# A change to a kernel

A Trainium2 kernel in raw Bass for eight cores. Each change is traced through the code before it is run; then its result is given, and at the end why.

## The inputs

From the reference program:

~~~python
kernel_name = 'mk_xattn_ffn_d2_seqx_r4_0f377d'
~~~

The reference program's inputs, by name, type and shape, before any split over the cores:

~~~text
x: float32 [2, 512, 1024]
ctx_4096: float32 [2, 1024, 1024]
mask_1x1xSxS2_ff0: float32 [1, 1, 512, 1024]
L0_xattn_x1_scale: float32 [1]
L0_xattn_x1_zp: float32 [1]
L0_xattn_x2_scale: float32 [1]
L0_xattn_x2_zp: float32 [1]
L0_ffn_W_base: float32 [1024, 1024]
L0_ffn_b_base: float32 [1024]
L0_ffn_W_router: float32 [8, 1024]
L0_ffn_lora_A: float32 [8, 16, 1024]
L0_ffn_lora_B: float32 [8, 1024, 16]
L1_xattn_q_proj_w: float32 [4096, 1024]
L1_xattn_k_proj_w: float32 [1024, 1024]
L1_xattn_v_proj_w: float32 [1024, 1024]
L1_xattn_o_proj_w: float32 [1024, 4096]
L1_xattn_q_norm_w: float32 [128]
L1_xattn_k_norm_w: float32 [128]
L1_ffn_A_w: float32 [512, 1024]
L1_ffn_B_w: float32 [1024, 512]
L1_ffn_Wq_w: float32 [16, 1024]
L1_ffn_keys: float32 [64, 16]
~~~

## The kernel

This version passes the check below. Parts that the changes do not touch are left out, as marked.

~~~python
from contextlib import ExitStack
import concourse.bass as bass
from concourse import mybir
F32 = mybir.dt.float32
F16 = mybir.dt.float16
I32 = mybir.dt.int32
BF16 = mybir.dt.bfloat16
ALU = mybir.AluOpType
ACT = mybir.ActivationFunctionType
NCORES = 8
P = 128
B = 2
S = 512
D = 1024
KV = 1024
KC = D // P
KT = KV // P
QT = S // P
NH, NG = 32, 8
HG = NH // NG
W512 = 512
# ... lines 22 to 24 left out
NX, XR, RD = 64, 8, 16
BOT = NX * XR
BC = BOT // P
BLK = KC * W512
PIECES = 4
PIECE = BLK // PIECES
SMALL = KC * RA
LN_EPS = 1e-5
RMS_EPS = 1e-5
WSC = 64.0
IWSC = 1.0 / WSC
# ... lines 36 to 41 left out
SCALING_TWO = 2.0
PASSES = ((0, 0), (0, 1), (1, 0))
# ... lines 44 to 50 left out
UNIT_BANKS = 3
STARTS = 4
FIRST_HALVES = (("ct", 0, 0), ("w", 0, 0), ("ct", 1, 0), ("w", 0, 1), ("ct", 2, 0), ("w", 1, 0), ("w", 1, 1),
                ("ct", 0, 1), ("w", 2, 0), ("w", 2, 1), ("ct", 1, 1), ("ct", 2, 1), ("w", 3, 0), ("w", 3, 1))
WARM_UP, FILL = 30, 3
LAST_UNIT = {(k, b): u for u, (k, b, _) in enumerate(UNITS)}
W_BASE, W_K, W_V, W_Q, W_O, W_A, W_B = 0, 2, 4, 6, 14, 22, 23
ITEMS = [("V0", W_V, 0), ("V1", W_V + 1, 1), ("S", None, None), ("B0", W_BASE, 2), ("B1", W_BASE + 1, 0), ("K0", W_K, 2),
# ... lines 59 to 75 stand in the diff
CTX_EARLY = 4
ROWS_AFTER = {2: (0,), 3: (1,), 4: (2,), 5: (3,), 6: (4,), 7: (5,), 8: (6, 7)}
SPLIT_AFTER = {3: (4,), 4: (5,), 5: (6,), 6: (7,), 7: (8,), 8: (9,), 9: (10, 11), 10: (12, 13), 11: (14, 15), 12: (16, 17),
# ... lines 79 to 94 stand in the diff
DIVIDED_BY_DVE = [t % HG == HG - 1 and t != 2 * HG - 1 for t in range(NH)]
SINGLE = 3 * HG
SCORE_AFTER = {32: 0, 33: 1, 34: 2}
EXP_AFTER = {u + 1: t for u, t in SCORE_AFTER.items()}
LATE_CHUNKS = {0: ((NU - 3, 0, 6),), 1: ((NU - 3, 6, 8), (NU - 2, 0, 4)), 2: ((NU - 2, 4, 8), (NU - 1, 0, 2)), 3: ((NU - 1, 2, 8),)}
LATE_READ = {2: NU - 3, 3: NU - 2, 4: NU - 1}
LATE_TURN = {0: len(NORMED) - 4, 3: len(NORMED) - 3, 4: len(NORMED) - 2, 5: len(NORMED) - 1}
LATE_TURNED = {1: len(NORMED) - 4, 4: len(NORMED) - 3, 8: len(NORMED) - 2, 9: len(NORMED) - 1}
ROUTER_WITH = 3 * HG + 1
ONE_TURN = 18
C1_TURN, PRODUCT, H2_TURN, LOW, BASE1, LORA, H3_TURN = 5, 10, 12, 13, 14, 15, 17
class Links:
    def __init__(self, eng, sem):
        self.eng, self.sem, self.n = eng, sem, 0
    def mark(self, ins):
        self.n += 1
        ins.then_inc(self.sem, 1)
    def wait(self):
        self.eng.wait_ge(self.sem, self.n)
    def __call__(self, ins):
        self.mark(ins)
        self.wait()
def first_rsqrt(nc, v, y):
    return nc.vector.tensor_scalar(y.bitcast(I32), v.bitcast(I32), -0.5, RSQRT_BITS, ALU.mult, ALU.add)
def rsqrt(nc, link, v, y, s):
    link(first_rsqrt(nc, v, y))
    for _ in range(3):
        link(nc.vector.scalar_tensor_tensor(s, y, -0.5, y, ALU.mult, ALU.mult))
        link(nc.vector.tensor_tensor(s, s, v, ALU.mult))
        link(nc.vector.scalar_tensor_tensor(y, s, 1.5, y, ALU.add, ALU.mult))
def build(nc, x, ctx_kn, ctx_t, mask, quant, wblk, wra, lora_b, bias, normw, wqr, keys_t, out):
    with ExitStack() as mem:
        def sem(name):
            return mem.enter_context(nc.semaphore(name))
# ... lines 129 to 157 left out
        ot = [[h_mem[:, b * W512:(b + 1) * W512].bitcast(F16)[:, l * W512:(l + 1) * W512] for l in range(2)]
# ... lines 159 to 163 left out
        ident = sb("ident", [P, P], F32)
# ... lines 165 to 190 left out
        sc2 = sb("sc2", [P, 4], F32)
# ... lines 192 to 194 left out
        sco, rep2a, rep2b, ex2, gt = (c_mem[:, 4 * BOT + 2 * NX * i:4 * BOT + 2 * NX * (i + 1)].bitcast(F32)
                                      for i in range(5))
        zg = c_mem[:, 0:2 * BOT].bitcast(F32)
        zt = [c_mem[:, (2 + l) * BOT:(3 + l) * BOT].rearrange("p (k n) -> p k n", k=BC) for l in range(2)]
        psum = mem.enter_context(nc.psum_tensor("psum", [P, 8, W512], F32))
        bank = [psum[:, i, :] for i in range(8)]
        col_bank, prod_bank, low_bank = [bank[3], bank[4]], [bank[5], bank[6]], bank[7]
        c1_turned_bank = bank[5].bitcast(BF16).rearrange("p (k n) -> p k n", k=KT)
        turn_bank, share_bank = [bank[3], bank[4]], [bank[7], bank[2]]
        def value_bank(g, half=0):
# ... lines 205 to 207 left out
        def normed_bank(m):
            if m >= len(NORMED) - 2:
                return bank[len(NORMED) - 1 - m]
            return bank[7] if m >= ONE_TURN else bank[3 + m % 2]
        h4_bank, rq_bank, z_bank, zt_bank, y_bank = [bank[0], bank[1]], bank[6], [bank[3], bank[4]], bank[5], [bank[0], bank[1]]
        mean_bank = bank[4][:, 0:1]
# ... lines 214 to 217 left out
        norm_in = sem("norm_in")
        const_in, const_set, x_in, bias_in, mask_in, router_in = (
            sem(n) for n in ("const_in", "const_set", "x_in", "bias_in", "mask_in", "router_in"))
        w_in = [sem(f"w_in{r}") for r in range(RING_W)]
        w_hi, w_lo = sem("w_hi"), sem("w_lo")
        half_in = {(kind, n, half): sem(f"{kind}_start{n}_{half}") for kind, n, half in FIRST_HALVES}
        start_hi, start_lo = sem("start_hi"), sem("start_lo")
        ct_in = [sem(f"ct_in{r}") for r in range(RING_T)]
        ct_hi, ct_lo = sem("ct_hi"), sem("ct_lo")
        cn_in = [sem(f"cn_in{r}") for r in range(RING_N)]
        c_lin, c_round, c2_done, c2_summed = sem("c_lin"), sem("c_round"), sem("c2_done"), sem("c2_summed")
        qc_done, v_links, gate = sem("qc_done"), sem("v_links"), sem("gate")
        unit_done, unit_used = sem("unit_done"), sem("unit_used")
        v_hi, sq_done = sem("v_hi"), sem("sq_done")
        turned, t_hi, t_lo = sem("turned"), sem("t_hi"), sem("t_lo")
        h_done = sem("h_done")
        x_lin, x_round, c1_done, c1_turned, c1_copied = (
            sem(n) for n in ("x_lin", "x_round", "c1_done", "c1_turned", "c1_copied"))
        prod_done = sem("prod_done")
        h_turned, h_hi, h_lo = sem("h_turned"), sem("h_hi"), sem("h_lo")
        low_done, exp_ask, exp_done = sem("low_done"), sem("exp_ask"), sem("exp_done")
        hg_done, hg_turned, hg_hi, hg_lo = sem("hg_done"), sem("hg_turned"), sem("hg_hi"), sem("hg_lo")
        half_done, base_done = sem("half_done"), sem("base_done")
        scored, masked, exped, recip = (sem(n) for n in ("scored", "masked", "exped", "recip"))
# ... lines 242 to 248 stand in the diff
        z_turned, z_hi, z_lo = sem("z_turned"), sem("z_hi"), sem("z_lo")
        y_done, y_added, out_sent = sem("y_done"), sem("y_added"), sem("out_sent")
        mean_lo, mean_done, sq_summed, root_links = sem("mean_lo"), sem("mean_done"), sem("sq_summed"), sem("root_links")
        def columns(q):
            return SMALL if q == FIRST["S"] else PIECE
        def staged(q):
            return stage[:, q % RING_W, 0:columns(q)]
        def parts(q, l):
            item, c = SPLITS[q]
            if ITEMS[item][0] == "S":
                return small[l][:, c * SMALL:c * SMALL + columns(q)]
            return w_slot[ITEMS[item][2]][l][:, c * PIECE:(c + 1) * PIECE]
        def blocks(name, k):
            slot = next(s for n, _, s in ITEMS if n == name)
# ... lines 263 to 265 left out
        def start_columns(half):
            return slice(half * PIECE // 2, (half + 1) * PIECE // 2)
        def loads_before(n, ring, starts):
            return n // ring + (n % ring >= starts)
        def lo_wait(eng, q):
            eng.wait_ge(w_lo, q + 1)
        def split_wait(eng, name):
            n = [item for item, _, _ in ITEMS].index(name)
            lo_wait(eng, SPLITS.index((n, PIECES - 1)))
        def slot_free(eng, name):
            if name in ("V0", "V1", "B0", "S"):
# ... lines 277 to 281 left out
            elif name == "A":
                eng.wait_ge(scored, TILES // 2)
            elif name == "B":
                eng.wait_ge(o_done, NG // 2)
            elif name[0] == "O" and int(name[1]) >= 2:
                eng.wait_ge(share_done, 2 * (int(name[1]) - 1))
            else:
                before = {"B1": ("V", 0), "Q1": ("V", 1), "Q2": ("Q", 0), "Q3": ("Q", 1), "K1": ("Q", 2), "Q4": ("K", 0),
                          "Q5": ("Q", 3), "Q6": ("Q", 4), "Q7": ("Q", 6), "O0": ("K", 1), "O1": ("Q", 7)}[name]
                eng.wait_ge(unit_done, LAST_UNIT[before] + 1)
        def small_views():
            wra_s = [w[:, 0:SMALL].rearrange("p (k n) -> p k n", k=KC) for w in small]
            return wra_s, [w[:, SMALL:] for w in small]
        def value_columns(g, half):
# ... lines 296 to 305 stand in the diff
            @block.sync
            def _(sp):
                def load_w(q):
                    item, c = SPLITS[q]
                    name, blk, _ = ITEMS[item]
                    if q >= RING_W:
                        lo_wait(sp, q - RING_W)
                    if name == "S":
# ... lines 314 to 325 left out
                for kind, n, half in FIRST_HALVES:
                    cols = start_columns(half)
                    if kind == "ct":
                        sp.dma_start(ct_f[n][:, cols], ctx_t[n, :, cols]).then_inc(half_in[kind, n, half], 16)
                    else:
                        first = n * PIECE + half * PIECE // 2
                        sp.dma_start(staged(n)[:, cols], wblk[ITEMS[0][1], :, first:first + PIECE // 2])\
# ... lines 333 to 356 left out
                for i, (n, cols) in enumerate(LAST_PIECES):
                    sp.wait_ge(y_added, i + 1)
                    sp.dma_start(out[:, n * W512 + cols.start:n * W512 + cols.stop], x_half(n)[:, cols]).then_inc(out_sent, 16)
                sp.wait_ge(out_sent, 16 * len(LAST_PIECES))
            @block.gpsimd
            def _(pool):
                nc.gpsimd.memset(ident[:, :], 0.0).then_inc(const_set, 1)
# ... lines 364 to 371 left out
            def _(act):
                def high(q):
                    item, c = SPLITS[q]
                    if c == 0:
                        slot_free(act, ITEMS[item][0])
                    act.wait_ge(w_in[q % RING_W], 16 * loads_before(q, RING_W, STARTS))
                    if ITEMS[item][0] == "O7":
                        nc.scalar.activation(parts(q, 0), staged(q), ACT.Copy, scale=WSC,
                                             accum_out=w_sum[:, c:c + 1]).then_inc(w_hi, 1)
                    else:
                        nc.scalar.activation(parts(q, 0), staged(q), ACT.Copy, scale=WSC).then_inc(w_hi, 1)
# ... lines 383 to 392 left out
                def split_turned(n, banks):
                    for c in range(2):
                        act.wait_ge(h_turned, 2 * n + c + 1)
# ... lines 396 to 407 left out
                def unit(u):
# ... lines 409 to 419 left out
                    for j in range(HG):
                        ins = nc.scalar.activation(junk[:, j * P:(j + 1) * P], bank[u % UNIT_BANKS][:, j * P:(j + 1) * P],
                                                   ACT.Square, accum_out=ss[:, m % 2, 0, j:j + 1])
                    ins.then_inc(sq_done, 1)
                    if m and u < NU - LATE:
                        turned_high(m - 1)
                def between(u):
# ... lines 427 to 430 left out
                    if u == 2:
                        act.wait_ge(h_done, 1)
# ... lines 433 to 457 left out
                def value_high(g, half=0):
                    act.wait_ge(o_done, g + half + 1)
                    if g >= 2:
                        act.wait_ge(share_done, 2 * (g - 1))
                    cols = value_columns(g, half)
                    nc.scalar.activation(ot[g % 2][0][:, cols], value_bank(g, half)[:, cols], ACT.Copy).then_inc(o_hi, 1)
# ... lines 464 to 467 left out
                for kind, n, half in FIRST_HALVES:
                    cols = start_columns(half)
# ... lines 470 to 473 left out
                    else:
                        nc.scalar.activation(parts(n, 0)[:, cols], staged(n)[:, cols], ACT.Copy, scale=WSC)\
                            .then_inc(w_hi if half else start_hi, 1)
                for t in range(RING_T, CTX_EARLY):
                    ctx_high(t)
                for u in range(NU - LATE):
# ... lines 480 to 485 left out
                    for q in SPLIT_AFTER.get(u, ()):
                        high(q)
                for t in range(TILES):
                    g, i = t // HG, t % HG
# ... lines 490 to 503 left out
                                             turn_bank[c].rearrange("p (k n) -> p k n", k=4), ACT.Copy).then_inc(p_hi, 1)
                    if t == TILES - 1:
                        value_high(NG - 1, 0)
                    if t in LATE_READ:
                        unit(LATE_READ[t])
                    if t in LATE_TURNED:
# ... lines 510 to 520 stand in the diff
                                         accum_out=sq_sum[:, c:c + 1]).then_inc(sq_summed, 1)
                split_turned(2, h4_bank)
                for c in range(2):
                    square_sum(c)
                act.wait_ge(rq_done, 1)
                nc.scalar.activation(rq[:, :], rq_bank[0:RD, 0:P], ACT.Copy, scale=IWSC).then_inc(rq_copied, 1)
                act.wait_ge(exp2_ask, 1)
                nc.scalar.activation(ex2, sco, ACT.Exp, scale=st[:, 19:20], bias=sc2[:, 0:1]).then_inc(exp2_done, 1)
# ... lines 529 to 532 left out
            def _(dve):
                link = Links(dve, v_links)
                def low(q):
                    dve.wait_ge(w_hi, q + 1)
                    nc.vector.scalar_tensor_tensor(parts(q, 1), staged(q), WSC, parts(q, 0), ALU.mult, ALU.subtract)\
                        .then_inc(w_lo, 1)
# ... lines 539 to 543 left out
                def ctx_round(j):
                    dve.wait_ge(c_lin, j + 1)
                    nc.vector.tensor_scalar(ctx_f[j % RING_N], ctx_f[j % RING_N], QMAX, RND, ALU.min, ALU.add)\
                        .then_inc(c_round, 1)
                def ctx_shift(j):
# ... lines 549 to 551 left out
                    if j:
# ... lines 553 to 555 left out
                        nc.vector.tensor_tensor(c2_sum, c2[:, j - 1, :] if j == 1 else c2_sum, c2[:, j, :], ALU.add)\
# ... lines 557 to 568 left out
                def normalise():
                    rsqrt(nc, link, st[:, 14:15], st[:, 15:16], st[:, 16:17])
                    nc.vector.tensor_scalar(h[:, :], xa[:, :], st[:, 12:13], st[:, 15:16], ALU.subtract, ALU.mult)\
                        .then_inc(h_done, 1)
# ... lines 573 to 628 left out
                def between(u):
# ... lines 630 to 638 left out
                    if u == 2:
                        dve.wait_ge(x_lin, 1)
                        nc.vector.tensor_scalar(h[:, :], h[:, :], QMAX, RND, ALU.min, ALU.add).then_inc(x_round, 1)
# ... lines 642 to 662 left out
                    if u == PRODUCT + 1:
                        normalise()
                        dve.wait_ge(bias_in, 16)
                        dve.wait_ge(h_done, 2)
# ... lines 667 to 688 left out
                for kind, n, half in FIRST_HALVES:
                    cols = start_columns(half)
# ... lines 691 to 698 left out
                    else:
                        if half:
                            dve.wait_ge(w_hi, n + 1)
# ... lines 702 to 704 left out
                nc.vector.reciprocal(qc[:, 0:1], qp[:, 0:1]).then_inc(qc_done, 1)
                nc.vector.reciprocal(qc[:, 1:2], qp[:, 2:3]).then_inc(qc_done, 1)
# ... lines 707 to 712 left out
                def add_mask(t):
# ... lines 714 to 718 left out
                    nc.vector.tensor_tensor_reduce(
                        out=prob[r].rearrange("p (n w) -> p n w", n=2), in0=psum[:, score_bank(t):score_bank(t) + 2, :],
                        in1=maskt[:, :].rearrange("p (n w) -> p n w", n=2), scale=-1.0, scalar=BIG,
                        op0=ALU.add, op1=ALU.min, accum_out=stat[:, 0, r:r + 1]).then_inc(masked, 1)
                def invert(t):
                    r = t % RING_E
                    dve.wait_ge(exped, t + 1)
                    nc.vector.reciprocal(stat[:, 2, r:r + 1], stat[:, 1, r:r + 1]).then_inc(recip, 1)
# ... lines 727 to 730 left out
                def value_low(g, half=0):
                    dve.wait_ge(o_hi, g + half + 1)
                    cols = value_columns(g, half)
                    nc.vector.tensor_tensor(ot[g % 2][1][:, cols], value_bank(g, half)[:, cols], ot[g % 2][0][:, cols],
                                            ALU.subtract).then_inc(o_lo, 1)
                def share_add(g, n):
                    dve.wait_ge(share_done, 2 * g + n + 1)
                    if (g - 1, n) in ADDED:
                        dve.wait_ge(share_used, added(g - 1, n))
                    nc.vector.scalar_tensor_tensor(x_half(n), share_bank[n], IWSC, x_half(n), ALU.mult, ALU.add)\
                        .then_inc(share_used, 1)
                for t in range(RING_T, CTX_EARLY):
                    ctx_low(t)
                for u in range(NU - LATE):
# ... lines 745 to 752 left out
                    for q in SPLIT_AFTER.get(u, ()):
                        low(q)
                for t in range(TILES):
                    g, i = t // HG, t % HG
                    if AHEAD <= t + 2 < TILES:
                        invert(t + 2)
                        if DIVIDED_BY_DVE[t + 2]:
# ... lines 760 to 767 stand in the diff
                        add_mask(t + AHEAD)
                    if t == ROUTER_WITH:
                        dve.wait_ge(wq_hi, 1)
                        nc.vector.scalar_tensor_tensor(wq_s[1][:, :], wq[:, :], WSC, wq_s[0][:, :],
                                                       ALU.mult, ALU.subtract).then_inc(wq_lo, 1)
                    for c in range(2):
                        part = [p[:, 4 * c:4 * c + 4, i * P:(i + 1) * P] for p in pt[g % 2]]
                        dve.wait_ge(p_hi, 2 * t + c + 1)
                        nc.vector.tensor_tensor(part[1], turn_bank[c].rearrange("p (k n) -> p k n", k=4), part[0],
                                                ALU.subtract).then_inc(p_lo, 1)
                    if t == TILES - 1:
                        value_low(NG - 1, 0)
                        dve.wait_ge(share_used, added(NG - 2, 0))
                        dve.sem_inc(gate, 1)
                        half_stats(0)
                    if t in LATE_READ:
# ... lines 784 to 797 stand in the diff
                whole_stats()
                first, first_w, first_eps, centre, gain = (st[:, i:i + 1] for i in (15, 16, 17, 18, 19))
# ... lines 800 to 814 stand in the diff
                root = Links(dve, root_links)
                root(nc.vector.tensor_tensor(var, sq_sum[:, 0:1], sq_sum[:, 1:2], ALU.add))
                root(nc.vector.tensor_scalar(var, var, 1.0 / D, first_eps, ALU.mult, ALU.add))
                root(first_rsqrt(nc, var, gain))
                def root_square():
                    root.mark(nc.vector.scalar_tensor_tensor(half_y, gain, -0.5, gain, ALU.mult, ALU.mult))
# ... lines 821 to 823 left out
                def root_step():
                    root.wait()
                    root.mark(nc.vector.scalar_tensor_tensor(gain, half_y, 1.5, gain, ALU.add, ALU.mult))
# ... lines 827 to 835 left out
                link.mark(nc.vector.tensor_copy(sco, rq_bank[:, 256:256 + NX]))
# ... lines 837 to 843 left out
                root_square()
                chain_wait()
                link.mark(nc.vector.max(m16[:, 1, :], rep2a))
                root_scale()
                root_step()
                root.wait()
# ... lines 850 to 877 stand in the diff
                def product(dst, left, right, first=True, last=True):
                    n = len(left)
                    for k in range(n):
                        for l, r in PASSES:
                            ins = nc.tensor.matmul(dst, left[k][l], right[k][r], start=(first and k == 0 and (l, r) == PASSES[0]),
                                                   stop=(last and k == n - 1 and (l, r) == PASSES[-1]))
                    return ins
                def warm(dst, n):
                    for _ in range(n):
                        nc.tensor.matmul(dst, ones[:, :], ones[:, :].unsqueeze(1).broadcast_to([P, W512 // P, P]),
                                         start=True, stop=True)
                def turn_half(banks, c, done):
                    for j in range(4):
                        k = 4 * c + j
                        ins = nc.tensor.transpose(banks[c][:, j * P:(j + 1) * P], h[:, k * P:(k + 1) * P], ident[:, :])
                    ins.then_inc(done, 1)
                def turn_rows(banks, done):
                    for c in range(2):
                        turn_half(banks, c, done)
                def first_half(kind, n):
                    return [x[:2] for x in FIRST_HALVES if not x[2]].index((kind, n)) + 1
                def unit(u, chunks=range(KC)):
                    kind, b, t = UNITS[u]
                    name = f"{kind}{b}"
                    w = blocks(name, KC)
                    new = u == 0 or (kind, b) not in [x[:2] for x in UNITS[:u]]
                    if u < UNIT_BANKS and chunks[-1] < KC // 2:
# ... lines 905 to 911 left out
                    for k in chunks:
                        if u == 0 and k < 2 * STARTS and k % 2 == 0:
                            pe.wait_ge(start_lo, first_half("w", k // 2))
                        elif (new and k % 2 == 0) or (u == 0 and k < 2 * STARTS):
                            lo_wait(pe, FIRST[name] + k // 2)
                        for l, r in PASSES:
                            left = ht[l][:, k, :] if kind == "Q" else ctx_s[l][:, t, k, :]
                            ins = nc.tensor.matmul(bank[u % UNIT_BANKS], left, w[r][:, k, :],
                                                   start=(k == 0 and (l, r) == PASSES[0]),
                                                   stop=(k == KC - 1 and (l, r) == PASSES[-1]))
                    if k == KC - 1:
                        ins.then_inc(unit_done, 1)
                def turn_unit(m):
# ... lines 925 to 927 left out
                    for j in range(HG):
                        ins = nc.tensor.transpose(normed_bank(m)[:, j * P:(j + 1) * P], kn[m % 2][:, j * P:(j + 1) * P],
                                                  ident[:, :])
                    ins.then_inc(turned, 1)
                def between(u):
                    wra_s, lb_s = small_views()
                    if u == C1_TURN:
                        pe.wait_ge(const_set, 6)
                        pe.wait_ge(c1_done, 1)
                        for k in range(KC):
                            ins = nc.tensor.transpose(c1_turned_bank[:, k, :], c1[:, k * P:(k + 1) * P], ident_b[:, :])
                        ins.then_inc(c1_turned, 1)
                    if u == PRODUCT:
# ... lines 941 to 943 left out
                        for n in range(2):
                            nc.tensor.matmul(col_bank[n], ones[:, :], c2_sum[:, n * W512:(n + 1) * W512], start=True, stop=True)
                            for k in range(KT):
                                ins = nc.tensor.matmul(prod_bank[n], c1t[:, k, :], c2[:, k, n * W512:(n + 1) * W512],
                                                       start=(k == 0), stop=(k == KT - 1))
                        ins.then_inc(prod_done, 1)
                    if u == H2_TURN:
                        pe.wait_ge(h_done, 2)
                        turn_rows(prod_bank, h_turned)
                    if u == LOW:
                        pe.wait_ge(h_lo, 2)
                        lo_wait(pe, FIRST["S"])
                        product(low_bank[:, 0:RA], [[x[:, k, :] for x in ht] for k in range(KC)],
                                [[x[:, k, :] for x in wra_s] for k in range(KC)]).then_inc(low_done, 1)
                    for o, at in enumerate((LOW, BASE1)):
                        if u == at:
                            if o:
                                pe.wait_ge(hg_done, 1)
                                nc.tensor.transpose(low_bank[:, 256:256 + ER], hg[:, :], ident[:, :]).then_inc(hg_turned, 1)
                            w = blocks(f"B{o}", KC)
                            split_wait(pe, f"B{o}")
                            product(prod_bank[o], [[x[:, k, :] for x in ht] for k in range(KC)],
                                    [[x[:, k, :] for x in w] for k in range(KC)], last=False).then_inc(half_done, 1)
                    if u == LORA:
                        pe.wait_ge(hg_lo, 1)
                        lo_wait(pe, FIRST["S"] + 1)
                        for o in range(2):
                            ins = product(prod_bank[o], [[x[:, :] for x in hgt]],
                                          [[x[:, o * W512:(o + 1) * W512] for x in lb_s]], first=False)
                        ins.then_inc(base_done, 1)
                    if u == H3_TURN:
                        pe.wait_ge(h_done, 3)
                        turn_rows(prod_bank, h_turned)
                def score(t):
                    g = t // HG
                    if t % HG == 0:
                        pe.wait_ge(t_lo, max(NORMED.index(LAST_UNIT["K", g // HG]), NORMED.index(LAST_UNIT["Q", g])) + 1)
# ... lines 981 to 988 left out
                    for n in range(2):
                        for l, r in PASSES:
                            ins = nc.tensor.matmul(bank[score_bank(t) + n], qt[l][:, t, :],
                                                   kt[r][:, g, n * W512:(n + 1) * W512],
                                                   start=((l, r) == PASSES[0]), stop=((l, r) == PASSES[-1]))
                    ins.then_inc(scored, 1)
                def turn(t):
                    by_dve = DIVIDED_BY_DVE[t]
                    pe.wait_ge(normed[by_dve], DIVIDED_BY_DVE[:t + 1].count(by_dve))
                    for c in range(2):
# ... lines 999 to 1002 left out
                        for j in range(4):
                            k = 4 * c + j
                            ins = nc.tensor.transpose(turn_bank[c][:, j * P:(j + 1) * P], prob[t % RING_E][:, k * P:(k + 1) * P],
                                                      ident[:, :])
                        ins.then_inc(p_turned, 1)
                def weigh(g, quarter):
                    if quarter == 0:
                        if g:
                            pe.wait_ge(share_used, added(g - 1, 1))
                        else:
                            pe.wait_ge(unit_used, NU - 1)
                        pe.wait_ge(p_lo, 2 * HG * (g + 1))
                    for k in (2 * quarter, 2 * quarter + 1):
                        for l, r in PASSES:
                            ins = nc.tensor.matmul(value_bank(g), v[l][:, g // HG, k, g % HG * P:(g % HG + 1) * P],
                                                   pt[g % 2][r][:, k, :], start=(k == 0 and (l, r) == PASSES[0]),
                                                   stop=(k == KT - 1 and (l, r) == PASSES[-1]))
                    if quarter == 3:
                        ins.then_inc(o_done, 1)
                def weigh_half(half):
                    g, cols = NG - 1, value_columns(NG - 1, half)
                    pe.wait_ge(masked, TILES - 1)
                    pe.wait_ge(p_lo, 2 * HG * g + HG * (half + 1))
                    for k in range(KT):
                        for l, r in PASSES:
                            ins = nc.tensor.matmul(value_bank(g, half)[:, cols], v[l][:, g // HG, k, g % HG * P:(g % HG + 1) * P],
# ... lines 1029 to 1046 stand in the diff
                warm(bank[7], WARM_UP)
                early = [(c, u) for c in range(2) for u in range(2)] + [(c, 2) for c in range(2)]
                for c, u in early + [(c, u) for c in range(2, 4) for u in range(UNIT_BANKS)]:
                    unit(u, range(c, c + 1))
                    if (c, u) in early[:2]:
                        warm(bank[7], FILL)
                for c, u in [(c, u) for c in range(2, PIECES) for u in range(UNIT_BANKS)]:
                    unit(u, range(2 * c, 2 * c + 2))
                for u in range(UNIT_BANKS, NU - LATE):
                    unit(u)
                    if u - 1 in NORMED:
                        turn_unit(NORMED.index(u - 1))
# ... lines 1059 to 1061 left out
                for t in range(TILES):
                    g, i = t // HG, t % HG
# ... lines 1064 to 1066 left out
                    for u, start, stop in LATE_CHUNKS.get(t, ()):
# ... lines 1068 to 1071 left out
                    elif g >= 1:
                        if t == TILES - 2:
                            weigh_half(0)
                        share(g - 1, i - 2)
                    if t in LATE_TURN:
                        turn_unit(LATE_TURN[t])
                weigh_half(1)
                for half in range(2):
                    if half:
                        pe.wait_ge(o_lo, NG + 1)
# ... lines 1082 to 1092 stand in the diff
                def rq_pass(l, r, chunks):
                    for k in chunks:
                        ins = nc.tensor.matmul(rq_bank[0:RD, 0:P], wq_v[l][:, k, :], ht[r][:, k, :],
                                               start=(k == 0 and (l, r) == (0, 0)), stop=(k == KC - 1 and (l, r) == (0, 1)))
                    return ins
                def z_pass(half, l, r, chunks=range(KC)):
                    cols = slice(half * BOT // 2, (half + 1) * BOT // 2)
                    for k in chunks:
# ... lines 1101 to 1121 stand in the diff
                    for k in range(half * BC // 2, (half + 1) * BC // 2):
                        ins = nc.tensor.transpose(zt_bank[:, k * P:(k + 1) * P], zg[:, k * P:(k + 1) * P], ident[:, :])
                    ins.then_inc(z_turned, 1)
                def y_half(n, half, cols=slice(0, W512)):
                    pe.wait_ge(z_lo, half + 1)
                    ks = range(half * BC // 2, (half + 1) * BC // 2)
                    return product(y_piece(n, cols), [[x[:, k, :] for x in zt] for k in ks],
                                   [[x[:, k, n * W512 + cols.start:n * W512 + cols.stop] for x in wb] for k in ks],
                                   first=half == 0, last=half == 1)
                z_pass(1, 0, 0)
                z_pass(1, 0, 1)
                turn_z(0)
                z_pass(1, 1, 0).then_inc(z_done, 1)
                split_wait(pe, "B")
                y_half(0, 0)
                turn_z(1)
                for n, cols in LAST_PIECES[1:]:
                    y_half(n, 0, cols)
                for n, cols in LAST_PIECES:
                    y_half(n, 1, cols).then_inc(y_done, 1)
def kernel(x, ctx_4096, mask_1x1xSxS2_ff0, L0_xattn_x1_scale, L0_xattn_x1_zp, L0_xattn_x2_scale, L0_xattn_x2_zp,
# ... lines 1143 to 1148 left out
    def blocks(w):
        return np.asarray(w).reshape(-1, W512, KC, P).transpose(0, 3, 2, 1).reshape(-1, P, BLK)
    def wide_blocks(w):
        return np.asarray(w).reshape(D, -1, HG, P).transpose(1, 3, 2, 0).reshape(-1, P, BLK)
# ... lines 1153 to 1179 left out
    ins = [nc.dram_tensor(n, a.shape, mybir.dt.from_np(a.dtype), kind="ExternalInput").ap()
# ... lines 1181 to 1185 left out
~~~

## The check

Each version is built for the chip and then run in the instruction-level simulator with its race detector on. The run must end, and the outputs must be finite and agree with the reference within bounds. A version can fail by a data race, a semaphore race, a deadlock, NaN or inf, wrong values, a read of memory that it has not written, or a refusal by the build. The simulator fills memory that was never written with NaN and refuses most reads of bytes that still belong to an earlier tile. The race detector takes semaphore waits and drains, with what follows from them, as order. Queue order serves between TensorE's matmuls and transposes, except in the row-tile case below; on another engine it does not order a compute instruction's write after an earlier compute instruction's read, whatever the distance. It also counts as data races, when nothing orders them, two engines on one PSUM bank and 32-partition quadrant, reads included; two matmuls from different row tiles of one tiling mode into one bank and quadrant; and two Pool instructions in which different Q7 cores both read or both write the same 16 partitions, the cores being counted from each operand's start partition. A wait on an engine's compute instruction covers its earlier compute instructions. Most reads of SBUF or PSUM bytes last written under another tensor's name are refused, padding included.

## Change 1, to the kernel above

~~~diff
--- before.py
+++ after.py
@@ -59,17 +59,16 @@
          ("Q0", W_Q, 0), ("Q1", W_Q + 1, 1), ("Q2", W_Q + 2, 0), ("Q3", W_Q + 3, 1), ("K1", W_K + 1, 0),
          ("Q4", W_Q + 4, 2), ("Q5", W_Q + 5, 1), ("Q6", W_Q + 6, 2), ("Q7", W_Q + 7, 2)]
 ITEMS += [(f"O{g}", W_O + g, 2 if g % 2 else 0) for g in range(NG)] + [("A", W_A, 3), ("B", W_B, 4)]
-A_WITH = {19: 0, 23: 1, 27: 2, 29: 3}
-A_ITEM = len(ITEMS) - 2
-FIRST, A_PIECES, SPLITS = {}, [], []
-for n, (name, _, _) in enumerate(ITEMS):
+A_ITEM, B_ITEM = ([name for name, _, _ in ITEMS].index(n) for n in "AB")
+BESIDE_O = {18: (B_ITEM, 0), 19: (A_ITEM, 0), 22: (B_ITEM, 1), 23: (A_ITEM, 1), 26: (B_ITEM, 2), 27: (A_ITEM, 2), 29: (A_ITEM, 3)}
+FIRST, SPLITS = {}, []
+for n, (name, _, _) in enumerate(ITEMS[:A_ITEM]):
     FIRST[name] = len(SPLITS)
-    if name != "A":
-        for c in range(2 if name == "S" else PIECES):
-            SPLITS.append((n, c))
-            if name[0] == "O" and HG * int(name[1]) + c in A_WITH:
-                A_PIECES.append(len(SPLITS))
-                SPLITS.append((A_ITEM, A_WITH[HG * int(name[1]) + c]))
+    for c in range(2 if name == "S" else PIECES):
+        SPLITS.append((n, c))
+        if name[0] == "O" and HG * int(name[1]) + c in BESIDE_O:
+            SPLITS.append(BESIDE_O[HG * int(name[1]) + c])
+SPLITS.append((B_ITEM, PIECES - 1))
 RING_W = 5
 RING_T = 3
 RING_N = 3
@@ -79,16 +78,17 @@
                14: (18, 19, 20, 21), 15: (22,), 16: (23, 24), 17: (25, 26), 18: (27, 28), 19: (29, 30), 20: (31, 32), 21: (33,), 22: (34, 35), 23: (36, 37), 25: (38, 39), 26: (40, 41), 27: (42, 43), 28: (44, 45),
                29: (46, 47), 30: (48, 49), 31: (50, 51), 32: (52, 53), 35: (54, 55)}
 SPLIT_WITH = {0: (56, 57)}
-O_WITH = (3, 3, 4, 5, 6, 7, 8, 9, 10, 11, 11, 12, 13, 14, 15, 15)
+O_WITH = (2, 3, 5, 5, 6, 7, 8, 9, 10, 11, 11, 12, 13, 14, 15, 15)
 FIRST_O = [name for name, _, _ in ITEMS].index("O0")
 for g in range(NG):
     for c in range(PIECES):
         t = O_WITH[HG * g + c] if g < 4 else HG * g + c
         SPLIT_WITH[t] = SPLIT_WITH.get(t, ()) + (SPLITS.index((FIRST_O + g, c)),)
-        if t in A_WITH:
-            SPLIT_WITH[t] += (A_PIECES[A_WITH[t]],)
+        if t in BESIDE_O:
+            SPLIT_WITH[t] += (SPLITS.index(BESIDE_O[t]),)
+FIRST_O_END = SPLITS.index((FIRST_O, PIECES - 1))
 SPLIT_WITH[NH - 2] += SPLIT_WITH[NH - 1]
-SPLIT_WITH[NH - 1] = (FIRST["B"], FIRST["B"] + 1)
+SPLIT_WITH[NH - 1] = (len(SPLITS) - 1,)
 TILES = NH
 AHEAD = 3
 RING_E = 4
@@ -242,7 +242,7 @@
         normed = [sem("normed_act"), sem("normed_dve")]
         p_turned, p_hi, p_lo = sem("p_turned"), sem("p_hi"), sem("p_lo")
         o_done, o_hi, o_lo = sem("o_done"), sem("o_hi"), sem("o_lo")
-        share_done, share_used = sem("share_done"), sem("share_used")
+        share_done, share_used, last_used = sem("share_done"), sem("share_used"), sem("last_used")
         wq_hi, wq_lo, rq_done, rq_copied, sc_done = (
             sem(n) for n in ("wq_hi", "wq_lo", "rq_done", "rq_copied", "sc_done"))
         exp2_ask, exp2_done, z_done, zg_done = sem("exp2_ask"), sem("exp2_done"), sem("z_done"), sem("zg_done")
@@ -296,10 +296,12 @@
             return slice(half * W512 // 2, (half + 1) * W512 // 2) if g == NG - 1 else slice(0, W512)
         def x_half(n):
             return xa[:, n * W512:(n + 1) * W512]
-        ADDED = [(g, 1) for g in range(NG - 2)] + [(g, n) for g in (NG - 2, NG - 1) for n in range(2)]
+        ADDED = [(g, 1) for g in range(NG - 2)] + [(NG - 2, 0), (NG - 2, 1), (NG - 1, 0)]
         def added(g, n):
             return ADDED.index((g, n)) + 1
         LAST_PIECES = ((0, slice(0, W512)), (1, slice(0, W512 // 2)), (1, slice(W512 // 2, W512)))
+        def last_share(n, cols):
+            return (bank[5] if cols.start else share_bank[n])[:, cols]
         def y_piece(n, cols):
             return (bank[3] if cols.start else y_bank[n])[:, cols]
         with nc.Block() as block:
@@ -510,11 +512,9 @@
                         turned_high(LATE_TURNED[t])
                     for q in SPLIT_WITH.get(t, ()):
                         high(q)
-                high(FIRST["B"] + 2)
                 value_high(NG - 1, 1)
-                high(FIRST["B"] + 3)
                 def square_sum(c):
-                    act.wait_ge(h_done, 4 + c)
+                    act.wait_ge(h_done, 4 + 2 * c)
                     if c:
                         act.wait_ge(sq_summed, 1)
                     nc.scalar.activation(junk[:, :], h[:, c * W512:(c + 1) * W512], ACT.Square,
@@ -760,8 +760,8 @@
                             divide(t + 2)
                     if i == 2 and g >= 1:
                         value_low(g - 1)
-                    if i == 0 and g >= 2:
-                        share_add(g - 2, 1)
+                    if t == HG + 2:
+                        low(FIRST_O_END)
                     if i == 3 and (g - 1, 0) in ADDED:
                         share_add(g - 1, 0)
                     if t + AHEAD < TILES:
@@ -784,14 +784,17 @@
                         unit(LATE_READ[t])
                     if t in LATE_TURNED:
                         turned_low(LATE_TURNED[t])
-                    for q in SPLIT_WITH.get(t, ()):
-                        low(q)
+                    for n, q in enumerate(SPLIT_WITH.get(t, ())):
+                        if q != FIRST_O_END:
+                            low(q)
+                        if n == 0 and i == HG - 1 and 1 <= g < NG - 1:
+                            share_add(g - 1, 1)
                 share_add(NG - 2, 1)
                 dve.wait_ge(share_used, added(NG - 2, 1))
                 dve.sem_inc(gate, 1)
                 half_stats(1)
                 value_low(NG - 1, 1)
-                dve.wait_ge(w_hi, FIRST["B"])
+                dve.wait_ge(w_hi, len(SPLITS) - 1)
                 link(nc.vector.tensor_scalar(w_mean[0][:, :], w_sum[:, :], 1.0 / D, None, ALU.mult))
                 nc.vector.scalar_tensor_tensor(w_mean[1][:, :], w_sum[:, :], 1.0 / D, w_mean[0][:, :],
                                                ALU.mult, ALU.subtract).then_inc(mean_lo, 1)
@@ -800,15 +803,14 @@
                 link(first_rsqrt(nc, st[:, 14:15], first))
                 link(nc.vector.tensor_scalar(first_w, first, IWSC, None, ALU.mult))
                 link(nc.vector.tensor_scalar(first_eps, first, first, LN_EPS, ALU.mult, ALU.mult))
-                low(FIRST["B"] + 2)
                 dve.wait_ge(mean_done, 1)
                 link(nc.vector.scalar_tensor_tensor(centre, mean_bank, IWSC, st[:, 12:13], ALU.mult, ALU.add))
                 link(nc.vector.tensor_scalar(h[:, :], xa[:, :], centre, first, ALU.subtract, ALU.mult))
-                for n in range(2):
-                    dve.wait_ge(share_done, 2 * (NG - 1) + n + 1)
-                    nc.vector.scalar_tensor_tensor(h[:, n * W512:(n + 1) * W512], share_bank[n], first_w,
-                                                   h[:, n * W512:(n + 1) * W512], ALU.mult, ALU.add).then_inc(h_done, 1)
-                low(FIRST["B"] + 3)
+                for i, (n, cols) in enumerate(LAST_PIECES):
+                    dve.wait_ge(share_done, 2 * (NG - 1) + i + 1)
+                    part = h[:, n * W512 + cols.start:n * W512 + cols.stop]
+                    nc.vector.scalar_tensor_tensor(part, last_share(n, cols), first_w, part, ALU.mult, ALU.add)\
+                        .then_inc(h_done, 1)
                 split_turned(2, h4_bank)
                 dve.wait_ge(sq_summed, 2)
                 var, half_y = st[:, 14:15], st[:, 13:14]
@@ -850,28 +852,38 @@
                 nc.vector.tensor_scalar(sc2[:, 0:1], m16[:, 0, 0:1], -1.0, gain, ALU.mult, ALU.mult).then_inc(exp2_ask, 1)
                 chain_wait()
                 link(nc.vector.match_replace(rep2b, m16[:, 1, :], rep2a, -BIG))
-                share_add(NG - 1, 0)
                 dve.wait_ge(exp2_done, 1)
                 link(nc.vector.scalar_tensor_tensor(gt, rep2b, -BIG, ex2, ALU.is_equal, ALU.mult,
                                                     accum_out=sc2[:, 1:2]))
-                link(nc.vector.reciprocal(sc2[:, 2:3], sc2[:, 1:2]))
-                link(nc.vector.tensor_scalar(sc2[:, 3:4], sc2[:, 2:3], gain, SCALING_TWO * IWSC, ALU.mult, ALU.mult))
-                link(nc.vector.tensor_scalar(gt, gt, sc2[:, 3:4], None, ALU.mult))
-                for half in range(2):
+                def gate_z(half):
                     experts, cols = slice(half * NX // 2, (half + 1) * NX // 2), slice(half * BOT // 2, (half + 1) * BOT // 2)
                     dve.wait_ge(z_done, half + 1)
-                    nc.vector.tensor_tensor(zg[:, cols].rearrange("p (e r) -> p e r", r=XR),
-                                            z_bank[half][:, cols].rearrange("p (e r) -> p e r", r=XR),
-                                            gt[:, experts].unsqueeze(2).broadcast_to([P, NX // 2, XR]), ALU.mult)\
-                        .then_inc(zg_done, 1)
+                    nc.vector.scalar_tensor_tensor(zg[:, cols].rearrange("p (e r) -> p e r", r=XR),
+                                                   z_bank[half][:, cols].rearrange("p (e r) -> p e r", r=XR), IWSC,
+                                                   gt[:, experts].unsqueeze(2).broadcast_to([P, NX // 2, XR]),
+                                                   ALU.mult, ALU.mult).then_inc(zg_done, 1)
+                def gated_low(half):
                     dve.wait_ge(z_hi, half + 1)
                     nc.vector.tensor_tensor(zt_half(1, half), zt_turned(half), zt_half(0, half), ALU.subtract)\
                         .then_inc(z_lo, 1)
-                share_add(NG - 1, 1)
+                gate_z(0)
+                share_add(NG - 1, 0)
+                gated_low(0)
+                gate_z(1)
+                for n, cols in LAST_PIECES[1:]:
+                    part = x_half(n)[:, cols]
+                    ins = nc.vector.scalar_tensor_tensor(part, last_share(n, cols), IWSC, part, ALU.mult, ALU.add)
+                    ins.then_inc(last_used, 1)
+                gated_low(1)
+                link(nc.vector.reciprocal(sc2[:, 2:3], sc2[:, 1:2]))
+                link(nc.vector.tensor_scalar(sc2[:, 3:4], sc2[:, 2:3], gain, SCALING_TWO * IWSC, ALU.mult, ALU.mult))
                 for i, (n, cols) in enumerate(LAST_PIECES):
-                    dve.wait_ge(share_used, added(NG - 1, n))
+                    if i == 0:
+                        dve.wait_ge(share_used, added(NG - 1, n))
+                    else:
+                        dve.wait_ge(last_used, i)
                     dve.wait_ge(y_done, i + 1)
-                    nc.vector.scalar_tensor_tensor(x_half(n)[:, cols], y_piece(n, cols), IWSC, x_half(n)[:, cols],
+                    nc.vector.scalar_tensor_tensor(x_half(n)[:, cols], y_piece(n, cols), sc2[:, 3:4], x_half(n)[:, cols],
                                                    ALU.mult, ALU.add).then_inc(y_added, 1)
             @block.tensor
             def _(pe):
@@ -1029,18 +1041,25 @@
                                                    pt[g % 2][r][:, k, cols], start=(k == 0 and (l, r) == PASSES[0]),
                                                    stop=(k == KT - 1 and (l, r) == PASSES[-1]))
                     ins.then_inc(o_done, 1)
-                def share(g, n, heads=range(HG)):
+                def share(g, n, heads=range(HG), cols=slice(0, W512)):
                     w = blocks(f"O{g}", HG)
                     if n == 0 and g == 0:
                         pe.wait_ge(t_lo, len(NORMED) - 2)
                     elif g == NG - 1:
                         pe.wait_ge(share_used, added(g - 1, n))
                     pe.wait_ge(o_lo, g + 2 if g == NG - 1 and heads[0] else g + 1)
+                    if g == 0 and n == 0:
+                        for i in heads:
+                            lo_wait(pe, SPLITS.index((FIRST_O, i)))
+                            ins = product(share_bank[n], [[x[:, i * P:(i + 1) * P] for x in ot[g % 2]]],
+                                          [[x[:, i, 0:W512] for x in w]], first=i == 0, last=False)
+                        ins.then_inc(share_done, 1)
+                        return
                     split_wait(pe, f"O{g}")
-                    ins = product(share_bank[n], [[x[:, i * P:(i + 1) * P] for x in ot[g % 2]] for i in heads],
-                                  [[x[:, i, n * W512:(n + 1) * W512] for x in w] for i in heads],
+                    ins = product(last_share(n, cols) if g == NG - 1 else share_bank[n], [[x[:, i * P:(i + 1) * P] for x in ot[g % 2]] for i in heads],
+                                  [[x[:, i, n * W512 + cols.start:n * W512 + cols.stop] for x in w] for i in heads],
                                   first=heads[0] == 0 and (g == 0 or (g - 1, n) in ADDED),
-                                  last=heads[-1] == HG - 1 and (g, n) in ADDED)
+                                  last=heads[-1] == HG - 1 and (g == NG - 1 or (g, n) in ADDED))
                     if heads[-1] == HG - 1:
                         ins.then_inc(share_done, 1)
                 pe.wait_ge(const_set, 3)
@@ -1082,11 +1101,14 @@
                         pe.wait_ge(mean_lo, 1)
                         product(mean_bank, [[x[:, i * P:(i + 1) * P] for x in ot[(NG - 1) % 2]] for i in range(HG)],
                                 [[x[:, i:i + 1] for x in w_mean] for i in range(HG)]).then_inc(mean_done, 1)
-                    for n in range(2):
-                        share(NG - 1, n, range(half * HG // 2, (half + 1) * HG // 2))
-                for c in range(2):
-                    pe.wait_ge(h_done, 4 + c)
-                    turn_half(h4_bank, c, h_turned)
+                    for n, cols in LAST_PIECES:
+                        share(NG - 1, n, range(half * HG // 2, (half + 1) * HG // 2), cols)
+                for i, (c, cols) in enumerate(LAST_PIECES):
+                    pe.wait_ge(h_done, 4 + i)
+                    for k in range((c * W512 + cols.start) // P, (c * W512 + cols.stop) // P):
+                        ins = nc.tensor.transpose(h4_bank[c][:, k % 4 * P:(k % 4 + 1) * P], h[:, k * P:(k + 1) * P], ident[:, :])
+                    if cols.stop == W512:
+                        ins.then_inc(h_turned, 1)
                 pe.wait_ge(wq_lo, 1)
                 wq_v = [x[:, :].rearrange("p (k n) -> p k n", k=KC) for x in wq_s]
                 wa, wb = blocks("A", KC), blocks("B", BC)
@@ -1101,21 +1123,20 @@
                         ins = nc.tensor.matmul(z_bank[half][:, cols], ht[l][:, k, :], wa[r][:, k, cols],
                                                start=(k == 0 and (l, r) == (0, 0)), stop=(k == KC - 1 and (l, r) == (1, 0)))
                     return ins
+                split_wait(pe, "A")
                 for c in range(2):
                     pe.wait_ge(h_hi, 5 + c)
                     for l in range(2):
                         rq_pass(l, 0, range(4 * c, 4 * c + 4))
-                split_wait(pe, "A")
-                z_pass(0, 0, 0, range(KC // 2))
+                    z_pass(0, 0, 0, range(4 * c, 4 * c + 4))
                 for c in range(2):
                     pe.wait_ge(h_lo, 5 + c)
                     ins = rq_pass(0, 1, range(4 * c, 4 * c + 4))
                 ins.then_inc(rq_done, 1)
-                z_pass(0, 0, 0, range(KC // 2, KC))
-                z_pass(0, 0, 1, range(KC // 4))
+                z_pass(0, 0, 1, range(KC // 2))
                 pe.wait_ge(rq_copied, 1)
                 nc.tensor.matmul(rq_bank[:, 256:256 + NX], rq[:, :], keys[:, :], start=True, stop=True).then_inc(sc_done, 1)
-                z_pass(0, 0, 1, range(KC // 4, KC))
+                z_pass(0, 0, 1, range(KC // 2, KC))
                 z_pass(0, 1, 0).then_inc(z_done, 1)
                 def turn_z(half):
                     pe.wait_ge(zg_done, half + 1)
~~~

### Trace

1. Hunks in order.
- Items: `A_WITH`/`A_PIECES` become `BESIDE_O`. Pieces of B join those of A between the O pieces, and B's last piece ends `SPLITS`. `FIRST` loses "A" and "B".
- Schedule: `O_WITH`, `SPLIT_WITH` and the new `FIRST_O_END` set the order of `w_hi`/`w_lo`.
- Semaphores: `last_used` is new. `ADDED` loses `(7,1)`. `last_share` puts the last quarter of the final share in `bank[5][:,256:512]`.
- ACT: the `high` calls for B at the tail go; `square_sum` waits `h_done` 4 and 6.
- DVE loop: `low(FIRST_O_END)` moves to t = 6; `share_add(g-1,1)` moves to i = 3.
- DVE tail: the `mean_lo` gate changes; h is built in three pieces; `gate_z`/`gated_low` replace the loop; the softmax scale moves onto y.
- PE: `share` takes `cols`, and `share(0,0)` waits piece by piece. The last share, the h transposes and `z_pass` are reordered.

2. Piece numbering. V0, V1, S, B0, B1, K0, Q0–Q3, K1, Q4–Q7 are 14·4 + 2 = 58 pieces, so O0 starts at 58, which agrees with `{0: (56, 57)}`. O0–O3 are 58..73. O4 is 74, 75, 76, then B piece 0 at 77, O4's last at 78, A0 at 79. O5 is 80–82, B1 piece 83, then 84, A1 85. O6 is 86–88, 89, 90, 91. O7 is 92, 93, A3 94, 95, 96. B's last is 97, so `len(SPLITS)` is 98.

3. Are `high` and `low` called in increasing q? `SPLIT_WITH`: t=2 58, t=3 59, t=5 (60,61), t=6 62, 7: 63, 8: 64, 9: 65, 10: 66, 11: (67,68), 12: 69, 13: 70, 14: 71, 15: (72,73), 16: 74, 17: 75, 18: (76,77), 19: (78,79), 22: (82,83), 29: (93,94), 30: (95,96), 31: (97,). DVE skips 61 at t=5 and issues it at t = HG+2 = 6, ahead of 62. The order is monotone on both engines, so `w_hi >= q+1` and `w_lo >= q+1` keep their meaning.

4. Is slot B free at t=18? `slot_free` waits `o_done >= 4`, placed before the piece with c == 0, which is 77. That is the same wait as before, only met earlier. Group 3's weighing must finish by then, and ACT already needs `o_done >= 4` for `value_high(3)`. DVE's low write follows through `w_hi`. The lines that place slot 4 are left out; the printed wait is the one that governs it.

5. `share(0,0)`: each head waits 58..61 in turn, then one product with `first=i==0`, `last=False`. `(0,0)` is not in `ADDED`, so group 1 continues with `first=False`. DVE issues `low(61)` at t=6 before `add_mask(9)`, and its `w_hi` 62 was raised by ACT at t=5. No cycle is visible.

6. `share_add(g-1,1)` at t=7, 11, ..., 27 gives (0,1)..(5,1), `share_used` 1..6. The condition `n == 0` needs a nonempty `SPLIT_WITH`; t = 7, 11, 15, 19, 23, 27 all have one. At t=7 it waits `share_done >= 2`, from PE's `share(0,1)`, which needs `o_lo` 1 and w_lo 62, both raised by DVE earlier. `weigh(g,0)` waits `added(g-1,1)`, which now arrives sooner. Then (6,0)=7, (6,1)=8, (7,0)=9. This closes.

7. Last share counts. `share_done` stands at 14 after group 6; the three pieces raise it to 15, 16, 17, and DVE waits `2*7+i+1` = 15, 16, 17. `h_done` goes 4, 5, 6; PE waits `4+i`; `h_turned` gets its two increments at cols.stop 512; `square_sum(1)` waits 6. This closes.
`mean_lo` path: `w_hi >= 97` covers q 96, the last O7 piece, so `w_sum` is complete.

8. Scale algebra: before, zg = z·gt·(gain/sum)·2·IWSC and y·IWSC. Now zg = z·IWSC·gt and y·(gain/sum·2·IWSC). The same product. `sc2[:,3:4]` is written under `link`, so it is complete before the final adds.

9. `bank[5]` across the tail. Writer: `share(7,1,heads,slice(256,512))` into `last_share` = `bank[5][:,256:512]`. First reader: DVE's h piece i=2, after `share_done` 17. Second reader: the `LAST_PIECES[1:]` loop, `scalar_tensor_tensor(part, last_share(n, cols), IWSC, ...)`, which adds the share to x. Who else names bank 5? The unpacking `h4_bank, rq_bank, z_bank, zt_bank, y_bank = ..., bank[6], [bank[3], bank[4]], bank[5], ...` gives `zt_bank = bank[5]`. BC = 4, so `turn_z(0)` writes columns 0..255 and `turn_z(1)` writes k = 2, 3, columns 256..511: exactly the stored share.

10. Is `turn_z(0)` harmful? It waits `zg_done` 1 and writes only columns 0..255. DVE meanwhile runs `share_add(7,0)` on bank 7, then `gated_low(0)`, which waits `z_hi` 1 and so comes after the transposes. The Trainium skill's page on PSUM says `first_mm` clears bits and not data, so columns 256..511 keep their values. This half closes.

11. Is `turn_z(1)` ordered after the second reader? DVE order: `gate_z(1)`, which raises `zg_done` to 2; then the add for (1, 0:256) from bank 2; then the add for (1, 256:512) from bank 5; then `gated_low(1)`. PE order: `z_pass(1,1,0)`, `split_wait(pe,"B")`, `y_half(0,0)` waiting `z_lo` 1, then `turn_z(1)`, whose only wait is `pe.wait_ge(zg_done, 2)`, followed directly by `nc.tensor.transpose(zt_bank[:, k*P:(k+1)*P], ...)`. That wait is satisfied by the completion of `gate_z(1)`, an instruction ahead of both adds. `last_used` rises after the adds, but only DVE waits on it. PE has no wait on `last_used` here; neither `z_lo` 1 nor `w_lo` covers the adds.

12. So PE's write of `bank[5][:,256:512]` and DVE's read of those bytes have no order. They are also two engines on one bank and quadrant, which the PSUM page describes as a collision whatever the columns. If PE wins, x receives z values in place of the share. The old code had `share_add(NG-1,1)` on bank 2, which the transposes do not touch.

13. Remaining places: `y_half(0,0)` goes to bank 0 and y pieces for n=1 to banks 1 and 3, after both z halves. `gate_z(0)` has read bank 3 before `turn_z(0)`, hence before the later writes of bank 3. `z_pass` reordered keeps `start` at k=0 of pass (0,0). Whether `value_bank(7,1)` also names bank 5 is in left-out lines and is not used here.

14. Weighing: counts and orders of the split queue hold; no deadlock or semaphore fault is seen. The unordered pair in step 11 is missing its order on every schedule, whatever the timing. The forecast is a data race on bank 5 between the transposes of `turn_z(1)` and the DVE add of the last share piece.

Verdict before the run: it fails with a data race (chance of passing: 4 in 100).

### Result

The version failed with a data race.

~~~text
PsumBankConflict: PSUM bank conflict (core 0): PE WRITE(psum) and the earlier DVE READ(psum) both use PSUM bank 5, partitions 0-31, and nothing orders them: the earlier instruction is DVE instruction #772 and engine PE is only synchronized with DVE instructions through #770.
Prior Instruction I-2713 : DVE TensorScalarPtr out=[dt.float32@xa_set+768:[[1024, 128], [1, 256]]] in=[dt.float32@psum_set+2816:[[4096, 128], [1, 256]], 0.015625, dt.float32@xa_set+768:[[1024, 128], [1, 256]]] op0=AluOpType.mult reverse0=False op1=AluOpType.add reverse1=False apply_transpose=False is_tensor_scalar_addr=False is_scalar_tensor_tensor=True is_tensor_tensor_scan=False negate_second_output=False  update:S[last_used]++1
Current Instruction I-5308 :  PE Matmult wait:S[zg_done]>=2 out=[dt.float32@psum_set+2816:[[4096, 128], [1, 128]]] in=[dt.float32@ident_set:[[128, 128], [1, 128]], dt.float32@c_mem_set+256:[[8192, 128], [1, 128]]] start_tensor_calc=True stop_tensor_calc=True is_transpose=True tile_size=(128, 128) tile_position=(0, 0) 
~~~

## Trying a fix

Step 11 found it: DVE #772 is the second `last_used` add, reading `psum_set+2816`, bank 5 column 256. PE's transpose I-5308 waits only for `zg_done` 2, hence #770. `turn_z(1)` must also wait for `last_used` 2, which keeps the stored share and the DVE order.

~~~diff
--- before.py
+++ after.py
@@ -1141,4 +1141,6 @@
                 def turn_z(half):
                     pe.wait_ge(zg_done, half + 1)
+                    if half:
+                        pe.wait_ge(last_used, 2)
                     for k in range(half * BC // 2, (half + 1) * BC // 2):
                         ins = nc.tensor.transpose(zt_bank[:, k * P:(k + 1) * P], zg[:, k * P:(k + 1) * P], ident[:, :])
~~~

Both adds raise `last_used` once, and they stand before `gated_low(1)`, so count 2 arrives without anything from `turn_z(1)` and no cycle forms. The wait covers the reads of banks 2 and 5; `z_lo` 1 already covers `gated_low(0)`. Later y pieces use banks 0, 1 and 3, whose readers are ordered. What remains is a fault hidden behind this one, in the left-out lines or in the values of the moved scale. Chance of passing: 88 in 100.

The patched version passed the check.

The pass confirms that `last_used` 2 is enough order for `turn_z(1)`; the patched version was not run on a chip. The patch cures the fault: the stored share is read before it is overwritten. It gives up the overlap of those transposes with the two adds. Placing both adds before `gate_z(1)` would also order them through `zg_done` 2, by the rule that a wait on an engine's compute instruction covers its earlier compute instructions; that order was not run. The unchanged hunks passed together.

## Why change 1 failed

The check counts two engines on one PSUM bank and quadrant as a race unless waits or drains, with what follows from them, order them, and a wait on an engine's compute instruction covers that instruction and its earlier compute instructions, not its later ones. Before the change the n = 1 share lay whole in bank 2, which the transposes never write. A chip could lose unread data, and the Trainium skill's PSUM page describes such an overlap as a collision with wrong data and an error status.

The trace in hindsight. Steps 9 and 11 decided it: the one names the shared bank, the other the wait that comes too early. Recounted, the piece numbers 58 to 97, the `share_used` values 1 to 9, the `share_done` values 15 to 17 and the columns hold. Step 4 rested partly on left-out lines, for where ACT calls `value_high(3)` and where slot 4 lies. The patched version keeps every hunk of the change, so its pass also bears out the closures of steps 3 to 8, among them the three-piece share and h counts of step 7. No second fault showed.

To carry over. When a value is parked in another PSUM bank and read again late, list every alias of that bank and check that waits order each later access by another engine after the last read. A count raised by that read or by a later compute instruction of its engine serves; one raised by an instruction ahead of the read does not.
